# A change to a kernel

A Trainium2 kernel in Tile for eight cores. Each change is traced through the code before it is run; then its result is given, and at the end why.

## The inputs

From the reference program:

~~~python
kernel_name = 'mk_seq_postln_d1_jaxref_r8_49287e'
~~~

The reference program's inputs, by name, type and shape, before any split over the cores:

~~~text
L0_attn_hidden_states: bfloat16 [4, 512, 256]
L0_attn_w_qkv: bfloat16 [768, 256]
L0_attn_w_o: bfloat16 [256, 256]
L0_ffn_router_w: bfloat16 [256, 16]
L0_ffn_W1: bfloat16 [16, 256, 512]
L0_ffn_W2: bfloat16 [16, 512, 256]
~~~

## The kernel

This version passes the check below.

~~~python
import concourse.bass as bass
from concourse import mybir
AF = mybir.ActivationFunctionType
OP = mybir.AluOpType
BF = mybir.dt.bfloat16
F32 = mybir.dt.float32
AX = mybir.AxisListType
NH, NE, CAP, EPS = 16, 16, 64, 1e-5
def input_shard_spec():
    return {"L0_attn_hidden_states": (("core_a", "core_b"), None, None)}
def kernel(tc, ins, outs):
    nc = tc.nc
    x = ins["L0_attn_hidden_states"]
    wqkv, wo, rw = ins["L0_attn_w_qkv"], ins["L0_attn_w_o"], ins["L0_ffn_router_w"]
    W1, W2 = ins["L0_ffn_W1"], ins["L0_ffn_W2"]
    out = outs[0]
    import numpy as np
    mtab = np.zeros((2, 128, 2), np.float32)
    mtab[0, :, 1] = 1.0
    mtab[1, :, 0] = 1.0
    mdram = nc.inline_tensor(mtab, name="slot5_owner")
    PS = bass.MemoryType.PSUM
    from contextlib import ExitStack
    es = ExitStack()
    cst = es.enter_context(tc.tile_pool(name="cst", bufs=1))
    big = es.enter_context(tc.tile_pool(name="big", bufs=1))
    wk = es.enter_context(tc.tile_pool(name="wk", bufs=2))
    wq_sb = big.tile([128, 6, 256], BF, name="wq_sb")
    wq_v = wqkv.rearrange("(b p) h -> p b h", p=128)
    x_sb = big.tile([128, 4, 256], BF, name="x_sb")
    msk = cst.tile([128, 2], F32, name="msk")
    w1_sb = big.tile([128, NE, 2, 512], BF, name="w1_sb")
    w2_sb = big.tile([128, NE, 4, 256], BF, name="w2_sb")
    wo_sb = big.tile([128, 2, 256], BF, name="wo_sb")
    raug = cst.tile([128, 2, 17], BF, name="raug")
    nc.sync.dma_start(out=x_sb[:], in_=x[0].rearrange("(b p) h -> p b h", p=128))
    nc.scalar.dma_start(out=wq_sb[:, 0:4], in_=wq_v[:, 0:4])
    nc.sync.dma_start(out=wq_sb[:, 4:6], in_=wq_v[:, 4:6])
    nc.sync.dma_start(out=wo_sb[:], in_=wo.rearrange("(b p) h -> p b h", p=128))
    nc.sync.dma_start(out=raug[:, :, 0:16], in_=rw.rearrange("(b p) e -> p b e", p=128))
    for e0, e1 in ((0, 4), (4, 8), (8, 12), (12, 16)):
        nc.sync.dma_start(out=w1_sb[:, e0:e1], in_=W1[e0:e1].rearrange("e (b p) f -> p e b f", p=128))
    hs = nc.sync.partition_id() % 2
    nc.sync.dma_start(out=msk[:], in_=mdram[bass.ds(hs, 1), :, :].rearrange("o p c -> (o p) c"))
    for e0, e1 in ((0, 4), (4, 8), (8, 12), (12, 14), (14, 16)):
        nc.sync.dma_start(out=w2_sb[:, e0:e1], in_=W2[e0:e1].rearrange("e (b p) f -> p e b f", p=128))
    hv = nc.vector.partition_id() % 2
    ha = nc.scalar.partition_id() % 2
    hp_ = nc.tensor.partition_id() % 2
    nc.scalar.preload_act_table(AF.Exp)
    warm = cst.tile([128, 512], BF, name="warm")
    nc.vector.memset(warm[:], 0.0)
    ident = cst.tile([128, 128], BF, name="ident")
    nc.gpsimd.memset(ident[:], 1.0)
    nc.gpsimd.affine_select(out=ident[:], in_=ident[:], compare_op=OP.is_equal, fill=0.0, base=0,
                            pattern=[[-1, 128]], channel_multiplier=1)
    hmask = cst.tile([128, 8], F32, name="hmask")
    nc.gpsimd.memset(hmask[:], 0.25)
    nc.gpsimd.affine_select(out=hmask[:], in_=hmask[:], compare_op=OP.is_ge, fill=0.0, base=0,
                            pattern=[[-16, 8]], channel_multiplier=1)
    nc.gpsimd.affine_select(out=hmask[:], in_=hmask[:], compare_op=OP.is_ge, fill=0.0, base=15,
                            pattern=[[16, 8]], channel_multiplier=-1)
    causal = cst.tile([128, 128], BF, name="causal")
    nc.gpsimd.memset(causal[:], 1.0)
    nc.gpsimd.affine_select(out=causal[:], in_=causal[:], compare_op=OP.is_ge, fill=0.0, base=0,
                            pattern=[[1, 128]], channel_multiplier=-1)
    v_sb = big.tile([128, 4, NH, 17], BF, name="v_sb")
    nc.gpsimd.memset(v_sb[:, :, :, 16:17], 1.0)
    below = cst.tile([128, 128], BF, name="below")
    nc.gpsimd.memset(below[:], 1.0)
    nc.gpsimd.affine_select(out=below[:], in_=below[:], compare_op=OP.is_gt, fill=0.0, base=0,
                            pattern=[[1, 128]], channel_multiplier=-1)
    ones = cst.tile([128, 128], BF, name="ones")
    nc.gpsimd.memset(ones[:], 1.0)
    mhalf = cst.tile([128, 1], F32, name="mhalf")
    nc.gpsimd.memset(mhalf[:], -0.5)
    nc.gpsimd.memset(raug[:, :, 16:17], 1.0 / 256)
    slotno = cst.tile([128, CAP, NE], BF, name="slotno")
    nc.gpsimd.iota(slotno[:], pattern=[[1, CAP], [0, NE]], base=-256, channel_multiplier=0,
                   allow_small_or_imprecise_dtypes=True)
    wT = big.tile([128, 2, 768], BF, name="wT")
    xT = big.tile([128, 4, 2, 128], BF, name="xT")
    woM = big.tile([128, 2, 273], BF, name="woM")
    qm = big.tile([128, 2, 8, 256], BF, name="qm")
    qs = big.tile([128, 2, 256], BF, name="qs")
    kT = big.tile([128, 2, 512], BF, name="kT")
    v5 = big.tile([128, 2, NH * 17], BF, name="v5")
    csum = cst.tile([128, 16], F32, name="csum")
    at = big.tile([128, 2, 256], BF, name="at")
    atT = big.tile([128, 2, 2, 128], BF, name="atT")
    x1h = big.tile([128, 2, 256], BF, name="x1h")
    sel = big.tile([128, 2, CAP, NE], BF, name="sel")
    selw = big.tile([128, 2, CAP, NE], BF, name="selw")
    selT = big.tile([128, 2, 8, 128], BF, name="selT")
    xsT = big.tile([128, 2, NE, CAP], BF, name="xsT")
    hT = big.tile([128, NE, 4, CAP], BF, name="hT")
    y_sb = big.tile([128, 8, 256], BF, name="y_sb")
    fin = [big.tile([128, 256], BF, name=f"fin{a}") for a in range(2)]
    every = [big.tile([128, 8, 256], BF, name=f"every{a}") for a in range(2)]
    top = cst.tile([128, 2, NE], BF, name="top")
    ET = mybir.EngineType
    es.enter_context(tc.manual_schedule(engines={ET.PE, ET.Activation, ET.DVE, ET.Pool, ET.SP}))
    ps = es.enter_context(tc.tile_pool(name="ps", bufs=2, space=PS, reuse_waits="tile"))
    def bank(dt=F32, tag="m"):
        return ps.tile([128, 512 if dt == F32 else 1024], dt, name=tag, tag=tag)
    def double(dt=F32):
        return ps.tile([128, 1024 if dt == F32 else 2048], dt, name="sc", tag="sc")
    vcopy = nc.vector.tensor_copy
    acopy = nc.scalar.copy
    spare = bank(tag="o")
    def busy(n, cols=512):
        for _ in range(n):
            nc.tensor.matmul(spare[:, 0:cols], lhsT=warm[:, 0:128], rhs=warm[:, 0:cols])
    busy(6)
    o_ps = [ps.tile([128, NH, 17], F32, name="o", tag="o") for i in range(2)]
    def chunks(ap):
        return ap.rearrange("p d (b c) -> p d b c", c=128)
    def transposes(tv, src, blks):
        tv = tv.rearrange("p (d b c) -> p d b c", d=2, b=len(blks))
        for i, b in enumerate(blks):
            for d in range(2):
                nc.tensor.transpose(tv[:, d, i, :], src[:, b, d * 128:(d + 1) * 128], ident[:])
        return tv
    tx = double(BF)
    for b in range(4):
        for d in range(2):
            c0 = (b * 2 + d) * 128
            nc.tensor.transpose(tx[:, c0:c0 + 128], x_sb[:, b, d * 128:(d + 1) * 128], ident[:])
    def slot(eng, s, off):
        eng(xT[:, s].rearrange("p d c -> p (d c)"), tx[:, bass.ds(off, 256)])
    slot(vcopy, 0, hv * 256)
    slot(vcopy, 1, 768 - hv * 256)
    slot(acopy, 2, 256 - ha * 256)
    slot(acopy, 3, 512 - ha * 512)
    tw = double(BF)
    vcopy(chunks(wT[:])[:, :, 0:3:2], transposes(tw[:, 0:512], wq_sb, [0, 2]))
    acopy(chunks(wT[:])[:, :, 1:4:2], transposes(tw[:, 1024:1536], wq_sb, [1, 3]))
    def project(t):
        qk = double()
        for d in range(2):
            nc.tensor.matmul(qk[:, 0:256], lhsT=wT[:, d, t * 128:(t + 1) * 128], rhs=xT[:, 0:2, d, :],
                             start=(d == 0), stop=(d == 1))
        for s0 in (0, 2):
            for d in range(2):
                nc.tensor.matmul(qk[:, 512 + s0 * 128:768 + s0 * 128],
                                 lhsT=wT[:, d, 256 + t * 128:256 + (t + 1) * 128], rhs=xT[:, s0:s0 + 2, d, :],
                                 start=(d == 0), stop=(d == 1))
        return qk
    def heads(t, js, eng):
        for j in js:
            eng.tensor_scalar(out=qm[:, t, j, :], in0=qs[:, t, :], scalar1=hmask[:, j:j + 1], scalar2=None,
                              op0=OP.mult)
    KB = {"AA": 0, "BA": 0, "BB": 128, "BC": 256, "55": 384}
    VB = {"AA": 0, "BA": 0, "BB": 1, "BC": 2}
    units = [("AA", 0), ("55", 0), ("AA", 1), ("55", 1), ("BB", 0), ("BA", 0), ("BC", 0), ("BB", 1), ("BA", 1),
             ("BC", 1)]
    started = [False, False]
    scs, pts = {}, {}
    def scores(u):
        kind, t = units[u]
        sc = scs[u] = double()
        q0 = 128 - hp_ * 128 if kind == "55" else 0 if kind == "AA" else 128
        for g in range(2):
            nc.tensor.matmul(sc[:, g * 512:(g + 1) * 512], lhsT=kT[:, t, KB[kind]:KB[kind] + 128],
                             rhs=qm[:, t, 4 * g:4 * g + 4, bass.ds(q0, 128)])
    def expo(u, pieces=1):
        pt = pts[u] = wk.tile([128, 8, 128], BF, name="pt", bufs=4)
        pf = pt[:].rearrange("p j c -> p (j c)")
        n = 1024 // pieces
        for i in range(pieces):
            r = nc.scalar.activation(pf[:, i * n:(i + 1) * n], scs[u][:, i * n:(i + 1) * n], AF.Exp)
        return r
    def mask(u, eng):
        pt = pts[u]
        eng.tensor_tensor(out=pt[:], in0=pt[:], in1=causal[:, None, :].to_broadcast([128, 8, 128]), op=OP.mult)
    def pv(u, tiles=(0, 1)):
        kind, t = units[u]
        for a in tiles:
            if kind != "55" and a != (kind[0] == "B"):
                continue
            for j in range(8):
                hh = t * 8 + j
                v = v5[:, a, hh * 17:hh * 17 + 17] if kind == "55" else v_sb[:, VB[kind], hh, :]
                nc.tensor.matmul(o_ps[a][:, hh, :], lhsT=pts[u][:, j, :], rhs=v, start=not started[a],
                                 stop=(u == 3 + 6 * a), skip_group_check=True)
                started[a] = True
    qk0 = project(0)
    vcopy(qs[:, 0, :], qk0[:, 0:256])
    acopy(kT[:, 0, 0:256], qk0[:, 512:768])
    heads(0, range(4), nc.vector)
    acopy(kT[:, 0, 256:512], qk0[:, 768:1024])
    qk1 = project(1)
    heads(0, range(4, 8), nc.vector)
    tv = transposes(bank(BF)[:, 0:512], wq_sb, [4, 5])
    acopy(chunks(wT[:])[:, :, 4:6], tv)
    scores(0)
    expo(0, 2)
    mask(0, nc.gpsimd)
    vcopy(qs[:, 1, :], qk1[:, 0:256])
    vps = []
    for g in range(2):
        v_ps = bank()
        vps.append(v_ps)
        for i in range(2):
            for d in range(2):
                nc.tensor.matmul(v_ps[:, i * 256:(i + 1) * 256], lhsT=xT[:, 2 * g + i, d, :],
                                 rhs=wT[:, d, 512:768], start=(d == 0), stop=(d == 1))
    scores(1)
    expo(1)
    acopy(kT[:, 1, :], qk1[:, 512:1024])
    heads(1, range(4), nc.vector)
    heads(1, range(4, 8), nc.vector)
    for g in range(2):
        vcopy(v_sb[:, 2 * g:2 * g + 2, :, 0:16], vps[g][:].rearrange("p (b h c) -> p b h c", b=2, h=NH))
    for i in range(2):
        nc.vector.tensor_scalar(out=v5[:, i, :], in0=v_sb[:, 3].rearrange("p h c -> p (h c)"),
                                scalar1=msk[:, i:i + 1], scalar2=None, op0=OP.mult)
    scores(2)
    expo(2)
    mask(2, nc.gpsimd)
    pv(0)
    scores(3)
    expo(3)
    pv(1)
    tv = transposes(bank(BF)[:, 0:512], wo_sb, [0, 1])
    vcopy(chunks(woM[:, :, 0:256]), tv)
    m_ps = bank()
    for t in range(2):
        for o in range(2):
            nc.tensor.matmul(m_ps[:, t * 17:(t + 1) * 17], lhsT=wo_sb[:, o, t * 128:(t + 1) * 128],
                             rhs=raug[:, o, :], start=(o == 0), stop=(o == 1))
    for o in range(2):
        nc.tensor.matmul(m_ps[:, 64:80], lhsT=ones[:], rhs=raug[:, o, 0:16], start=(o == 0), stop=(o == 1))
    vcopy(woM[:, :, 256:273], m_ps[:, 0:34].rearrange("p (t c) -> p t c", t=2))
    vcopy(csum[:], m_ps[:, 64:80])
    def stats(src):
        st = wk.tile([128, 6], F32, name="st")
        nc.vector.bn_stats(st[:], src)
        mv = wk.tile([128, 2], F32, name="mv")
        nc.vector.bn_aggr(mv[:], st[:])
        ve = wk.tile([128, 1], F32, name="ve")
        nc.vector.tensor_scalar_add(ve[:], mv[:, 1:2], EPS)
        rstd = wk.tile([128, 1], F32, name="rstd", bufs=4)
        nc.gpsimd.tensor_tensor(out=rstd[:], in0=ve[:], in1=mhalf[:], op=OP.pow)
        return mv, rstd
    def shift(mv, rstd):
        nb = wk.tile([128, 1], F32, name="nb", bufs=4)
        nc.vector.scalar_tensor_tensor(out=nb[:], in0=mv[:, 0:1], scalar=-1.0, in1=rstd[:], op0=OP.mult, op1=OP.mult)
        return nb
    def attn_out(a, t):
        rec = wk.tile([128, 8, 1], F32, name="rec")
        nc.vector.reciprocal(rec[:], o_ps[a][:, t * 8:t * 8 + 8, 16:17])
        nc.vector.tensor_tensor(out=at[:, a, t * 128:(t + 1) * 128].rearrange("p (h c) -> p h c", h=8),
                                in0=o_ps[a][:, t * 8:t * 8 + 8, 0:16], in1=rec[:].to_broadcast([128, 8, 16]),
                                op=OP.mult)
    def attn_turn(a, t):
        tp = bank(BF)
        nc.tensor.transpose(tp[:, 0:128], at[:, a, t * 128:(t + 1) * 128], ident[:])
        vcopy(atT[:, a, t, :], tp[:, 0:128])
    def base(a):
        mm = bank()
        blk = 3 - hp_ if a else hp_
        nc.tensor.matmul(mm[:, 0:256], lhsT=ident[:], rhs=x_sb[:, bass.ds(blk, 1), :], start=True, stop=False,
                         skip_group_check=True)
        for d in range(2):
            nc.tensor.matmul(mm[:, 256:273], lhsT=xT[:, a, d, :], rhs=raug[:, d, :], start=False, stop=False,
                             skip_group_check=True)
        return mm
    def oproj(a, t, mm):
        nc.tensor.matmul(mm[:, 0:273], lhsT=atT[:, a, t, :], rhs=woM[:, t, :], start=False, stop=(t == 1),
                         skip_group_check=True)
    def route(a, mm):
        st = wk.tile([128, 6], F32, name="st")
        lg = wk.tile([128, NE], F32, name="lg")
        v8 = wk.tile([128, 8], F32, name="v8")
        nc.vector.scalar_tensor_tensor(out=lg[:], in0=csum[:], scalar=mm[:, 272:273], in1=mm[:, 256:272],
                                       op0=OP.mult, op1=OP.subtract, reverse1=True)
        nc.vector.max(v8[:], lg[:])
        nc.vector.tensor_scalar(out=top[:, a, :], in0=lg[:], scalar1=v8[:, 1:2], scalar2=None, op0=OP.is_ge)
        rp = bank()
        nc.tensor.matmul(rp[:, 0:16], lhsT=below[:], rhs=top[:, a, :], start=True, stop=(a == 0))
        if a:
            nc.tensor.matmul(rp[:, 0:16], lhsT=ones[:], rhs=top[:, 0, :], start=False, stop=True)
        mv, rstd = stats(mm[:, 0:256])
        rr = wk.tile([128, NE], BF, name="rr")
        nc.vector.scalar_tensor_tensor(out=rr[:], in0=top[:, a, :], scalar=-256.0, in1=rp[:, 0:16],
                                       op0=OP.mult, op1=OP.add)
        return dict(lg=lg, v8=v8, rstd=rstd, mv=mv, rr=rr)
    def select(a, st, g):
        e = slice(g * 8, g * 8 + 8)
        nc.vector.tensor_tensor(out=sel[:, a, :, e], in0=slotno[:, :, e],
                                in1=st["rr"][:, None, e].to_broadcast([128, CAP, 8]), op=OP.is_equal)
    def normed(a, mm, st, eng):
        if eng is nc.scalar:
            nb = shift(st["mv"], st["rstd"])
            nc.scalar.activation(x1h[:, a, :], mm[:, 0:256], AF.Identity, bias=nb[:], scale=st["rstd"][:])
        else:
            nc.vector.tensor_scalar(out=x1h[:, a, :], in0=mm[:, 0:256], scalar1=st["mv"][:, 0:1],
                                    scalar2=st["rstd"][:], op0=OP.subtract, op1=OP.mult)
    def weigh(a, st):
        g = wk.tile([128, 2], F32, name="g")
        v8, lg = st["v8"], st["lg"]
        nc.vector.tensor_tensor(out=g[:, 0:1], in0=v8[:, 0:1], in1=v8[:, 1:2], op=OP.subtract)
        nc.vector.tensor_tensor(out=g[:, 0:1], in0=g[:, 0:1], in1=st["rstd"][:], op=OP.mult)
        nc.scalar.activation(g[:, 0:1], g[:, 0:1], AF.Tanh, scale=0.5)
        nc.vector.tensor_scalar(out=g[:, 1:2], in0=g[:, 0:1], scalar1=-0.5, scalar2=0.5, op0=OP.mult, op1=OP.add)
        wt = wk.tile([128, NE], F32, name="wt")
        nc.vector.tensor_scalar(out=wt[:], in0=lg[:], scalar1=v8[:, 0:1], scalar2=g[:, 0:1],
                                op0=OP.is_ge, op1=OP.mult)
        wb = wk.tile([128, NE], BF, name="wb")
        nc.vector.scalar_tensor_tensor(out=wb[:], in0=top[:, a, :], scalar=g[:, 1:2], in1=wt[:],
                                       op0=OP.mult, op1=OP.add)
        nc.vector.tensor_tensor(out=selw[:, a], in0=sel[:, a], in1=wb[:, None, :].to_broadcast([128, CAP, NE]),
                                op=OP.mult)
    def turn(a):
        tp = bank(BF)
        for pr in range(8):
            for i in range(2):
                nc.tensor.transpose(tp[i * 64:(i + 1) * 64, pr * 128:(pr + 1) * 128], selw[:, a, :, 2 * pr + i],
                                    ident[:])
        vcopy(selT[:, a].rearrange("p q t -> p (q t)"), tp[:])
    scores(4)
    pv(2)
    pv(3)
    expo(4)
    mmA = base(0)
    attn_out(0, 0)
    mask(4, nc.vector)
    attn_turn(0, 0)
    attn_out(0, 1)
    scores(5)
    attn_turn(0, 1)
    oproj(0, 0, mmA)
    oproj(0, 1, mmA)
    pv(4)
    expo(5)
    stA = route(0, mmA)
    scores(6)
    pv(5)
    expo(6)
    select(0, stA, 0)
    select(0, stA, 1)
    normed(0, mmA, stA, nc.vector)
    scores(7)
    expo(7)
    pv(6)
    mask(7, nc.vector)
    attn_out(1, 0)
    scores(8)
    expo(8)
    mmB = base(1)
    attn_turn(1, 0)
    oproj(1, 0, mmB)
    pv(7)
    weigh(0, stA)
    scores(9)
    expo(9)
    nc.scalar.preload_act_table(AF.Silu)
    pv(8)
    pv(9)
    spare2 = spare
    attn_out(1, 1)
    gp = [double() for g in range(2)]
    def gather(g, a):
        for d in range(2):
            nc.tensor.matmul(gp[g][:, d * 512:(d + 1) * 512], lhsT=x1h[:, a, d * 128:(d + 1) * 128],
                             rhs=sel[:, a, :, 8 * g:8 * g + 8].rearrange("p c e -> p e c"),
                             start=(a == 0), stop=(a == 1))
    attn_turn(1, 1)
    oproj(1, 1, mmB)
    gather(0, 0)
    gather(1, 0)
    stB = route(1, mmB)
    select(1, stB, 0)
    normed(1, mmB, stB, nc.scalar)
    select(1, stB, 1)
    for g in range(2):
        gather(g, 1)
        for d in range(2):
            (acopy if d == 0 else vcopy)(xsT[:, d, 8 * g:8 * g + 8, :].rearrange("p e c -> p (e c)"),
                                         gp[g][:, d * 512:(d + 1) * 512])
        if g == 0:
            weigh(1, stB)
    def up(pp):
        hp = double()
        for i in range(4):
            e = pp * 4 + i
            for f in range(4):
                c0 = (i * 4 + f) * CAP
                for d in range(2):
                    nc.tensor.matmul(hp[:, c0:c0 + CAP], lhsT=w1_sb[:, e, d, f * 128:(f + 1) * 128],
                                     rhs=xsT[:, d, e, :], start=(d == 0), stop=(d == 1))
            if i % 2:
                nc.scalar.activation(hT[:, e - 1:e + 1].rearrange("p e f c -> p (e f c)"),
                                     hp[:, (i - 1) * 256:(i + 1) * 256], AF.Silu)
    def down(pp):
        yp = bank(tag="o")
        for q in range(2):
            pr = pp * 2 + q
            for f in range(4):
                for i in range(2):
                    nc.tensor.matmul(yp[i * 64:(i + 1) * 64, q * 256:(q + 1) * 256],
                                     lhsT=hT[:, pr * 2 + i, f, :], rhs=w2_sb[:, pr * 2 + i, f, :],
                                     start=(f == 0), stop=(f == 3), skip_group_check=True)
            (vcopy if q else acopy)(y_sb[:, pr, :], yp[:, q * 256:(q + 1) * 256])
    for pp in range(4):
        up(pp)
    turn(0)
    turn(1)
    for pp in range(4):
        down(pp)
    cp = double()
    for a in range(2):
        cv = cp[:, a * 512:a * 512 + 256]
        nc.tensor.matmul(cv, lhsT=ident[:], rhs=x1h[:, a, :], start=True, stop=False)
        for pr in range(8):
            nc.tensor.matmul(cv, lhsT=selT[:, a, pr, :], rhs=y_sb[:, pr, :], start=False, stop=(pr == 7))
    s0 = stats(cp[:, 0:256])
    s1 = stats(cp[:, 512:768])
    nb = shift(*s1)
    nc.scalar.activation(fin[1][:], cp[:, 512:768], AF.Identity, bias=nb[:], scale=s1[1][:])
    nc.vector.tensor_scalar(out=fin[0][:], in0=cp[:, 0:256], scalar1=s0[0][:, 0:1], scalar2=s0[1][:],
                            op0=OP.subtract, op1=OP.mult)
    with tc.collective(replica_groups=[list(range(8))], shared_outs=[e[:] for e in every], sems=2) as cc:
        for a in range(2):
            n = cc.remote_dma_broadcast_einops(every[a][:], fin[a][:], remote_sem=cc.sems[a], repeat="R p f -> S p R f")
        for a in range(2):
            cc.wait_inc(cc.sems[a], n, acquire=[every[a][:]])
    for a in range(2):
        ev = every[a][:].rearrange("p (b h) f -> p b h f", h=2)
        for hh in range(2):
            blk = hh if a == 0 else 3 - hh
            eng = nc.sync if hh == 0 else nc.scalar
            eng.dma_start(out=out[:, blk * 128:(blk + 1) * 128, :].rearrange("b p f -> p b f"), in_=ev[:, :, hh, :])
    es.close()
~~~

## The check

Each version is built for the chip and then run in the instruction-level simulator with its race detector on. The run must end, and the outputs must be finite and agree with the reference within bounds. A version can fail by a data race, a semaphore race, a deadlock, NaN or inf, wrong values, a read of memory that it has not written, or a refusal by the build. The simulator fills memory that was never written with NaN and refuses most reads of bytes that still belong to an earlier tile. Tile gives a tile its slot at its first write; tiles of one tag take their slots in the order in which the code first writes them, while other ready work may be reordered; a deadlock over slots is found when the kernel is built. The race detector takes semaphore waits and drains, with what follows from them, as order. Queue order serves between TensorE's matmuls and transposes, except in the row-tile case below; on another engine it does not order a compute instruction's write after an earlier compute instruction's read, whatever the distance. It also counts as data races, when nothing orders them, two engines on one PSUM bank and 32-partition quadrant, reads included; two matmuls from different row tiles of one tiling mode into one bank and quadrant; and two Pool instructions in which different Q7 cores both read or both write the same 16 partitions, the cores being counted from each operand's start partition. A wait on an engine's compute instruction covers its earlier compute instructions. Most reads of SBUF or PSUM bytes last written under another tensor's name are refused, padding included.

## Change 1, to the kernel above

~~~diff
--- before.py
+++ after.py
@@ -14,11 +14,6 @@
     wqkv, wo, rw = ins["L0_attn_w_qkv"], ins["L0_attn_w_o"], ins["L0_ffn_router_w"]
     W1, W2 = ins["L0_ffn_W1"], ins["L0_ffn_W2"]
     out = outs[0]
-    import numpy as np
-    mtab = np.zeros((2, 128, 2), np.float32)
-    mtab[0, :, 1] = 1.0
-    mtab[1, :, 0] = 1.0
-    mdram = nc.inline_tensor(mtab, name="slot5_owner")
     PS = bass.MemoryType.PSUM
     from contextlib import ExitStack
     es = ExitStack()
@@ -40,8 +35,6 @@
     nc.sync.dma_start(out=raug[:, :, 0:16], in_=rw.rearrange("(b p) e -> p b e", p=128))
     for e0, e1 in ((0, 4), (4, 8), (8, 12), (12, 16)):
         nc.sync.dma_start(out=w1_sb[:, e0:e1], in_=W1[e0:e1].rearrange("e (b p) f -> p e b f", p=128))
-    hs = nc.sync.partition_id() % 2
-    nc.sync.dma_start(out=msk[:], in_=mdram[bass.ds(hs, 1), :, :].rearrange("o p c -> (o p) c"))
     for e0, e1 in ((0, 4), (4, 8), (8, 12), (12, 14), (14, 16)):
         nc.sync.dma_start(out=w2_sb[:, e0:e1], in_=W2[e0:e1].rearrange("e (b p) f -> p e b f", p=128))
     hv = nc.vector.partition_id() % 2
@@ -50,6 +43,11 @@
     nc.scalar.preload_act_table(AF.Exp)
     warm = cst.tile([128, 512], BF, name="warm")
     nc.vector.memset(warm[:], 0.0)
+    par = cst.tile([128, 2], F32, name="par")
+    nc.vector.memset(par[:, 0:1], 0.0)
+    nc.vector.memset(par[:, 1:2], 1.0)
+    nc.vector.tensor_copy(msk[:, 0:1], par[:, bass.ds(hv, 1)])
+    nc.vector.tensor_copy(msk[:, 1:2], par[:, bass.ds(1 - hv, 1)])
     ident = cst.tile([128, 128], BF, name="ident")
     nc.gpsimd.memset(ident[:], 1.0)
     nc.gpsimd.affine_select(out=ident[:], in_=ident[:], compare_op=OP.is_equal, fill=0.0, base=0,
@@ -64,6 +62,10 @@
     nc.gpsimd.memset(causal[:], 1.0)
     nc.gpsimd.affine_select(out=causal[:], in_=causal[:], compare_op=OP.is_ge, fill=0.0, base=0,
                             pattern=[[1, 128]], channel_multiplier=-1)
+    cbias = cst.tile([128, 4, 128], BF, name="cbias")
+    nc.gpsimd.memset(cbias[:], 0.0)
+    nc.gpsimd.affine_select(out=cbias[:], in_=cbias[:], compare_op=OP.is_ge, fill=-1e30, base=0,
+                            pattern=[[0, 4], [1, 128]], channel_multiplier=-1)
     v_sb = big.tile([128, 4, NH, 17], BF, name="v_sb")
     nc.gpsimd.memset(v_sb[:, :, :, 16:17], 1.0)
     below = cst.tile([128, 128], BF, name="below")
@@ -100,7 +102,8 @@
     top = cst.tile([128, 2, NE], BF, name="top")
     ET = mybir.EngineType
     es.enter_context(tc.manual_schedule(engines={ET.PE, ET.Activation, ET.DVE, ET.Pool, ET.SP}))
-    ps = es.enter_context(tc.tile_pool(name="ps", bufs=2, space=PS, reuse_waits="tile"))
+    ps_es = ExitStack()
+    ps = ps_es.enter_context(tc.tile_pool(name="ps", bufs=2, space=PS, reuse_waits="tile"))
     def bank(dt=F32, tag="m"):
         return ps.tile([128, 512 if dt == F32 else 1024], dt, name=tag, tag=tag)
     def double(dt=F32):
@@ -112,6 +115,7 @@
         for _ in range(n):
             nc.tensor.matmul(spare[:, 0:cols], lhsT=warm[:, 0:128], rhs=warm[:, 0:cols])
     busy(6)
+    spare_bf = bank(BF, tag="o")
     o_ps = [ps.tile([128, NH, 17], F32, name="o", tag="o") for i in range(2)]
     def chunks(ap):
         return ap.rearrange("p d (b c) -> p d b c", c=128)
@@ -158,18 +162,27 @@
     scs, pts = {}, {}
     def scores(u):
         kind, t = units[u]
-        sc = scs[u] = double()
+        if u == 0:
+            h0, h1 = bank(), bank()
+            scs[u] = [h0[:], h1[:]]
+            halves = scs[u]
+        else:
+            sc = double()
+            scs[u] = [sc[:]]
+            halves = [sc[:, 0:512], sc[:, 512:1024]]
         q0 = 128 - hp_ * 128 if kind == "55" else 0 if kind == "AA" else 128
         for g in range(2):
-            nc.tensor.matmul(sc[:, g * 512:(g + 1) * 512], lhsT=kT[:, t, KB[kind]:KB[kind] + 128],
-                             rhs=qm[:, t, 4 * g:4 * g + 4, bass.ds(q0, 128)])
-    def expo(u, pieces=1):
+            nc.tensor.matmul(halves[g], lhsT=kT[:, t, KB[kind]:KB[kind] + 128],
+                             rhs=qm[:, t, 4 * g:4 * g + 4, bass.ds(q0, 128)], start=True, stop=(kind != "AA"))
+            if kind == "AA":
+                nc.tensor.matmul(halves[g], lhsT=ident[:], rhs=cbias[:].rearrange("p j c -> p (j c)"),
+                                 start=False, stop=True)
+    def expo(u):
         pt = pts[u] = wk.tile([128, 8, 128], BF, name="pt", bufs=4)
         pf = pt[:].rearrange("p j c -> p (j c)")
-        n = 1024 // pieces
-        for i in range(pieces):
-            r = nc.scalar.activation(pf[:, i * n:(i + 1) * n], scs[u][:, i * n:(i + 1) * n], AF.Exp)
-        return r
+        n = 1024 // len(scs[u])
+        for i, piece in enumerate(scs[u]):
+            nc.scalar.activation(pf[:, i * n:(i + 1) * n], piece, AF.Exp)
     def mask(u, eng):
         pt = pts[u]
         eng.tensor_tensor(out=pt[:], in0=pt[:], in1=causal[:, None, :].to_broadcast([128, 8, 128]), op=OP.mult)
@@ -186,17 +199,25 @@
                 started[a] = True
     qk0 = project(0)
     vcopy(qs[:, 0, :], qk0[:, 0:256])
+    def ahead(t, j, qk):
+        nc.scalar.mul(qm[:, t, j, :], qk[:, 0:256], hmask[:, j:j + 1])
+    ahead(0, 4, qk0)
+    ahead(0, 5, qk0)
+    heads(0, range(4), nc.vector)
     acopy(kT[:, 0, 0:256], qk0[:, 512:768])
-    heads(0, range(4), nc.vector)
+    qk1 = project(1)
+    scores(0)
+    ahead(0, 6, qk0)
+    ahead(0, 7, qk0)
     acopy(kT[:, 0, 256:512], qk0[:, 768:1024])
-    qk1 = project(1)
-    heads(0, range(4, 8), nc.vector)
-    tv = transposes(bank(BF)[:, 0:512], wq_sb, [4, 5])
-    acopy(chunks(wT[:])[:, :, 4:6], tv)
-    scores(0)
-    expo(0, 2)
-    mask(0, nc.gpsimd)
+    tv = transposes(spare_bf[:, 0:512], wq_sb, [4, 5])
+    expo(0)
+    vcopy(chunks(wT[:])[:, :, 4:6], tv)
     vcopy(qs[:, 1, :], qk1[:, 0:256])
+    scores(1)
+    expo(1)
+    acopy(kT[:, 1, :], qk1[:, 512:1024])
+    heads(1, range(8), nc.vector)
     vps = []
     for g in range(2):
         v_ps = bank()
@@ -205,19 +226,13 @@
             for d in range(2):
                 nc.tensor.matmul(v_ps[:, i * 256:(i + 1) * 256], lhsT=xT[:, 2 * g + i, d, :],
                                  rhs=wT[:, d, 512:768], start=(d == 0), stop=(d == 1))
-    scores(1)
-    expo(1)
-    acopy(kT[:, 1, :], qk1[:, 512:1024])
-    heads(1, range(4), nc.vector)
-    heads(1, range(4, 8), nc.vector)
+    scores(2)
+    expo(2)
     for g in range(2):
         vcopy(v_sb[:, 2 * g:2 * g + 2, :, 0:16], vps[g][:].rearrange("p (b h c) -> p b h c", b=2, h=NH))
     for i in range(2):
         nc.vector.tensor_scalar(out=v5[:, i, :], in0=v_sb[:, 3].rearrange("p h c -> p (h c)"),
                                 scalar1=msk[:, i:i + 1], scalar2=None, op0=OP.mult)
-    scores(2)
-    expo(2)
-    mask(2, nc.gpsimd)
     pv(0)
     scores(3)
     expo(3)
@@ -238,9 +253,9 @@
         nc.vector.bn_stats(st[:], src)
         mv = wk.tile([128, 2], F32, name="mv")
         nc.vector.bn_aggr(mv[:], st[:])
+        rstd = wk.tile([128, 1], F32, name="rstd", bufs=4)
         ve = wk.tile([128, 1], F32, name="ve")
         nc.vector.tensor_scalar_add(ve[:], mv[:, 1:2], EPS)
-        rstd = wk.tile([128, 1], F32, name="rstd", bufs=4)
         nc.gpsimd.tensor_tensor(out=rstd[:], in0=ve[:], in1=mhalf[:], op=OP.pow)
         return mv, rstd
     def shift(mv, rstd):
@@ -270,18 +285,17 @@
         nc.tensor.matmul(mm[:, 0:273], lhsT=atT[:, a, t, :], rhs=woM[:, t, :], start=False, stop=(t == 1),
                          skip_group_check=True)
     def route(a, mm):
-        st = wk.tile([128, 6], F32, name="st")
         lg = wk.tile([128, NE], F32, name="lg")
         v8 = wk.tile([128, 8], F32, name="v8")
+        mv, rstd = stats(mm[:, 0:256])
         nc.vector.scalar_tensor_tensor(out=lg[:], in0=csum[:], scalar=mm[:, 272:273], in1=mm[:, 256:272],
                                        op0=OP.mult, op1=OP.subtract, reverse1=True)
         nc.vector.max(v8[:], lg[:])
         nc.vector.tensor_scalar(out=top[:, a, :], in0=lg[:], scalar1=v8[:, 1:2], scalar2=None, op0=OP.is_ge)
         rp = bank()
-        nc.tensor.matmul(rp[:, 0:16], lhsT=below[:], rhs=top[:, a, :], start=True, stop=(a == 0))
         if a:
-            nc.tensor.matmul(rp[:, 0:16], lhsT=ones[:], rhs=top[:, 0, :], start=False, stop=True)
-        mv, rstd = stats(mm[:, 0:256])
+            nc.tensor.matmul(rp[:, 0:16], lhsT=ones[:], rhs=top[:, 0, :], start=True, stop=False)
+        nc.tensor.matmul(rp[:, 0:16], lhsT=below[:], rhs=top[:, a, :], start=(a == 0), stop=True)
         rr = wk.tile([128, NE], BF, name="rr")
         nc.vector.scalar_tensor_tensor(out=rr[:], in0=top[:, a, :], scalar=-256.0, in1=rp[:, 0:16],
                                        op0=OP.mult, op1=OP.add)
@@ -312,8 +326,7 @@
                                        op0=OP.mult, op1=OP.add)
         nc.vector.tensor_tensor(out=selw[:, a], in0=sel[:, a], in1=wb[:, None, :].to_broadcast([128, CAP, NE]),
                                 op=OP.mult)
-    def turn(a):
-        tp = bank(BF)
+    def turn(a, tp):
         for pr in range(8):
             for i in range(2):
                 nc.tensor.transpose(tp[i * 64:(i + 1) * 64, pr * 128:(pr + 1) * 128], selw[:, a, :, 2 * pr + i],
@@ -358,8 +371,8 @@
     nc.scalar.preload_act_table(AF.Silu)
     pv(8)
     pv(9)
-    spare2 = spare
     attn_out(1, 1)
+    spare = bank(tag="o")
     gp = [double() for g in range(2)]
     def gather(g, a):
         for d in range(2):
@@ -367,60 +380,58 @@
                              rhs=sel[:, a, :, 8 * g:8 * g + 8].rearrange("p c e -> p e c"),
                              start=(a == 0), stop=(a == 1))
     attn_turn(1, 1)
+    gather(0, 0)
     oproj(1, 1, mmB)
-    gather(0, 0)
     gather(1, 0)
+    busy(1)
     stB = route(1, mmB)
+    turn(0, bank(BF))
     select(1, stB, 0)
     normed(1, mmB, stB, nc.scalar)
     select(1, stB, 1)
+    busy(4)
     for g in range(2):
         gather(g, 1)
         for d in range(2):
             (acopy if d == 0 else vcopy)(xsT[:, d, 8 * g:8 * g + 8, :].rearrange("p e c -> p (e c)"),
                                          gp[g][:, d * 512:(d + 1) * 512])
-        if g == 0:
-            weigh(1, stB)
-    def up(pp):
-        hp = double()
-        for i in range(4):
-            e = pp * 4 + i
+    weigh(1, stB)
+    ps_es.close()
+    ps = es.enter_context(tc.tile_pool(name="ps2", bufs=8, space=PS, reuse_waits="tile"))
+    def up(pr):
+        hp = bank(tag="b")
+        for i in range(2):
+            e = pr * 2 + i
             for f in range(4):
                 c0 = (i * 4 + f) * CAP
                 for d in range(2):
                     nc.tensor.matmul(hp[:, c0:c0 + CAP], lhsT=w1_sb[:, e, d, f * 128:(f + 1) * 128],
                                      rhs=xsT[:, d, e, :], start=(d == 0), stop=(d == 1))
-            if i % 2:
-                nc.scalar.activation(hT[:, e - 1:e + 1].rearrange("p e f c -> p (e f c)"),
-                                     hp[:, (i - 1) * 256:(i + 1) * 256], AF.Silu)
-    def down(pp):
-        yp = bank(tag="o")
-        for q in range(2):
-            pr = pp * 2 + q
-            for f in range(4):
-                for i in range(2):
-                    nc.tensor.matmul(yp[i * 64:(i + 1) * 64, q * 256:(q + 1) * 256],
-                                     lhsT=hT[:, pr * 2 + i, f, :], rhs=w2_sb[:, pr * 2 + i, f, :],
-                                     start=(f == 0), stop=(f == 3), skip_group_check=True)
-            (vcopy if q else acopy)(y_sb[:, pr, :], yp[:, q * 256:(q + 1) * 256])
-    for pp in range(4):
-        up(pp)
-    turn(0)
-    turn(1)
-    for pp in range(4):
-        down(pp)
-    cp = double()
+        nc.scalar.activation(hT[:, 2 * pr:2 * pr + 2].rearrange("p e f c -> p (e f c)"), hp[:], AF.Silu)
+    def down(pr):
+        yp = bank(tag="b")
+        for f in range(4):
+            for i in range(2):
+                nc.tensor.matmul(yp[i * 64:(i + 1) * 64, 0:256],
+                                 lhsT=hT[:, pr * 2 + i, f, :], rhs=w2_sb[:, pr * 2 + i, f, :],
+                                 start=(f == 0), stop=(f == 3), skip_group_check=True)
+        (vcopy if pr % 2 else acopy)(y_sb[:, pr, :], yp[:, 0:256])
+    for pr in range(8):
+        up(pr)
+    turn(1, bank(BF, tag="b"))
+    for pr in range(8):
+        down(pr)
+    cps = []
     for a in range(2):
-        cv = cp[:, a * 512:a * 512 + 256]
-        nc.tensor.matmul(cv, lhsT=ident[:], rhs=x1h[:, a, :], start=True, stop=False)
+        cp = bank(tag="b")
+        cps.append(cp)
+        nc.tensor.matmul(cp[:, 0:256], lhsT=ident[:], rhs=x1h[:, a, :], start=True, stop=False)
         for pr in range(8):
-            nc.tensor.matmul(cv, lhsT=selT[:, a, pr, :], rhs=y_sb[:, pr, :], start=False, stop=(pr == 7))
-    s0 = stats(cp[:, 0:256])
-    s1 = stats(cp[:, 512:768])
-    nb = shift(*s1)
-    nc.scalar.activation(fin[1][:], cp[:, 512:768], AF.Identity, bias=nb[:], scale=s1[1][:])
-    nc.vector.tensor_scalar(out=fin[0][:], in0=cp[:, 0:256], scalar1=s0[0][:, 0:1], scalar2=s0[1][:],
-                            op0=OP.subtract, op1=OP.mult)
+            nc.tensor.matmul(cp[:, 0:256], lhsT=selT[:, a, pr, :], rhs=y_sb[:, pr, :], start=False, stop=(pr == 7))
+    ss = [stats(cps[a][:, 0:256]) for a in range(2)]
+    for a in range(2):
+        nb = shift(*ss[a])
+        nc.scalar.activation(fin[a][:], cps[a][:, 0:256], AF.Identity, bias=nb[:], scale=ss[a][1][:])
     with tc.collective(replica_groups=[list(range(8))], shared_outs=[e[:] for e in every], sems=2) as cc:
         for a in range(2):
             n = cc.remote_dma_broadcast_einops(every[a][:], fin[a][:], remote_sem=cc.sems[a], repeat="R p f -> S p R f")
~~~

### Trace

1. Hunks in order.
- The `mtab`/`mdram`/`hs` table and its DMA into `msk` go. `par` [128,2] F32 and two vector copies fill `msk` instead.
- `cbias` [128,4,128] BF is built on Pool.
- `ps` moves into `ps_es`. `spare_bf` is a new tile of tag "o".
- `scores` unit 0 uses two "m" banks. "AA" units add a `cbias` matmul, and the masks of units 0 and 2 go.
- `ahead` writes `qm[:, t, j, :]` from ScalarE. The block from `project(0)` to `scores(2)` is reordered.
- `stats`, `route` and `turn` are reordered or take an argument. `spare` is rebound and `busy` calls are added.
- `ps_es.close()` is followed by `ps2`, 8 slots of tag "b". `up`, `down` and the combine go per bank, and `fin` is made wholly on ScalarE.

2. Does `msk` keep its values? The old row 0 was (0, 1) and row 1 was (1, 0). With hv = 0, `par[:, bass.ds(hv, 1)]` gives 0 and `par[:, bass.ds(1 - hv, 1)]` gives 1. With hv = 1 they give 1 and 0. Both columns of `par` are memset before the copies. The values match, and Tile tracks the same-engine read after write.

3. `cbias`: the predicate is column minus partition >= 0, so keys on partitions and queries on columns keep 0 in the causal half and take -1e30 elsewhere. This is the same shape of condition as `causal`. The matmul with `ident` adds it over 4·128 = 512 columns, one bank, into a group opened with `start=True`. The exponential of about -1e30 is 0, so replacing the multiplication by the mask is sound. `ident` and `cbias` are BF and are written before `scores(0)`.

4. Tag "o", two slots, in order of first write: `spare` by `busy(6)`, `spare_bf` by the transposes of `wq_sb` blocks 4 and 5, `o_ps[0]` by `pv(0)`, `o_ps[1]` by `pv(1)`, and then the new `spare` by `busy(1)`. `o_ps[0]` takes the first slot after `busy(6)`. `o_ps[1]` takes the second after `vcopy(chunks(wT[:])[:, :, 4:6], tv)`, which stands before `pv(1)`. The new `spare` needs `o_ps[0]` finished: its last matmul is in `pv(3)` and its last read is `attn_out(0, 1)`, both earlier. No cycle appears. `busy` looks up `spare` when called, so the rebinding serves it.

5. Tag "sc", two slots of two banks: `tx`, `tw`, `qk0`, `qk1`, then `scores(1)`. `scores(1)` takes the slot of `qk0`, whose readers are `vcopy(qs[:, 0, :]...)`, four `ahead` calls and two `acopy` calls. All of these come earlier and none waits on `scores(1)`. Tag "m": `h0` and `h1`, then `v_ps` twice, which need `expo(0)`, also earlier. Slots close here.

6. Who writes what `scores(0)` reads? Unit 0 is `("AA", 0)`, so t = 0 and q0 = 0. The stationary operand is `kT[:, 0, 0:128]`, written by `acopy(kT[:, 0, 0:256], qk0[:, 512:768])` before the call.

For the moving operand, g = 0 reads `qm[:, 0, 0:4, 0:128]`, written by `heads(0, range(4), nc.vector)`, which is before the call. g = 1 reads `qm[:, 0, 4:8, 0:128]`, that is j = 4, 5, 6 and 7.

7. The new order of the code is: `ahead(0, 4, qk0)`, `ahead(0, 5, qk0)`, `heads(0, range(4), nc.vector)`, `acopy(kT[:, 0, 0:256]...)`, `qk1 = project(1)`, `scores(0)`, `ahead(0, 6, qk0)`, `ahead(0, 7, qk0)`.

Are j = 6 and 7 written anywhere before? The old `heads(0, range(4, 8), nc.vector)` is removed. `qm` has no memset; it is only `big.tile([128, 2, 8, 256], BF, name="qm")`. The remaining writers of t = 0 are `heads` for 0..3 and `ahead` for 4..7. `heads(1, range(8), nc.vector)` writes t = 1 only. So at `scores(0)` the planes j = 6 and 7 have no writer yet.

8. Could a reordering save it? Dependencies are taken from the traced order, so the matmul of g = 1 comes before the two writes. `ahead(0, 6)` and `ahead(0, 7)` are held as writes after that read, rather than serving as its producers. With PE and Activation under `manual_schedule` no line moves them ahead either. The matmul therefore reads 2·128 columns of `qm` on all 128 partitions that nothing has written. The read is ordered against the later writes, so this is not a race and not a wait cycle.

9. What follows from it: `h1` columns 256..511 would become NaN, since those bytes hold the NaN fill. `expo(0)` would carry it into `pt` planes 6 and 7, and `pv(0)` into heads 6 and 7 of `o_ps[0]`. NaN downstream is a consequence of the unwritten read.

10. Remaining places, briefly. Units 1 and later of t = 0 run after `ahead(0, 7)`, so their reads are covered. In `route`, swapping the `ones` and `below` matmuls keeps the sum, with `start` on the first for each a. `turn(0, bank(BF))` reads `selw[:, 0]` after `weigh(0, stA)` and finds the slot of `rp` free after `rr`.

`up` fills c0 from 0 to 448, plus 64, which is 512 columns and one bank. `down` and `cp` use 256 columns. Eight slots of one bank fit the eight banks of PSUM that the Trainium skill gives, once `ps` is closed. `nc.scalar.mul` takes a [128,1] per-partition factor from SBUF, which the Trainium skill allows as a ScalarE scale pointer.

11. Weighing: no build refusal or slot cycle was found. The read of `qm[:, 0, 6:8, 0:128]` by `scores(0)` precedes its only writers on every schedule, and is met early in the run. NaN in the values comes only through that read, so the forecast is the unwritten read first, with NaN as the neighbouring reading.

Verdict before the run: it reads memory that it has not written, or goes out of bounds (chance of passing: 3 in 100).

### Result

The version read memory that it had not written, or went out of bounds.

~~~text
concourse.bass_interp.WorkerFailure: Worker process crashed during simulation: 1 (exit code 1), 2 (exit code 1), 3 (exit code 1), 4 (exit code 1), 5 (exit code 1), 6 (exit code 1), 7 (exit code 1), 8 (exit code 1)
Worker 1 raised RuntimeError: Attempt to read data for sbuf tensor qm_168 (id: 27) accessed memory that's partially uninitialized
(The other workers' errors are in this exception's `raised`, and on stderr.)
~~~

## Trying a fix

Steps 6 to 8 found this fault. The `qm_168` of the message is `qm`, and its partly uninitialized part is planes 6 and 7 of t = 0. The repair here is to trace `scores(0)` after `ahead(0, 7, qk0)`, their last writer; later `scores` calls are already covered.

~~~diff
--- before.py
+++ after.py
@@ -207,7 +207,7 @@
     acopy(kT[:, 0, 0:256], qk0[:, 512:768])
     qk1 = project(1)
-    scores(0)
     ahead(0, 6, qk0)
     ahead(0, 7, qk0)
+    scores(0)
     acopy(kT[:, 0, 256:512], qk0[:, 768:1024])
     tv = transposes(spare_bf[:, 0:512], wq_sb, [4, 5])
~~~

All eight planes of `qm[:, 0]` are now written before `scores(0)` reads them. The two `ahead` calls wait only on `qk0` and `hmask`, so ScalarE and TensorE form no wait cycle, and no slot is requested in another order. The remaining risk is a second fault that the crash hid, chiefly in the change from `ps` to `ps2` or in the `cbias` sums; on reading, both hold. Chance of passing: 88 in 100.

The patched version passed the check.

The run confirms that the order was the fault; the patched version was not run on a chip. The patch cures it: all eight planes have a writer before `scores(0)` reads them. It gives up only the place of `scores(0)` ahead of the last two `ahead` calls. The matmul of g = 1 reads planes 4 to 7 in one instruction and so must wait for both calls in any correct order; the matmul of g = 0 reads planes 0 to 3 and needs neither. No other place needs mending. The other hunks passed together; none was tested alone.

## Why change 1 failed

The rule comes from the check: a version can fail by a read of memory that it has not written. Dependencies follow the order of the code, so a write that stands after a read waits for it instead of feeding it. In the kernel before the change, `heads(0, range(4, 8), nc.vector)` stood ahead of `scores(0)` and protected it.

A chip would be harmed too (not run): by the code, the matmul would multiply whatever bytes those planes held, and heads 6 and 7 of unit 0 would be wrong.

The trace in hindsight. The forecast was right. Step 7 decided it, by listing the writers of `qm` for t = 0, and step 8 excluded a rescue by reordering. The count in step 8 holds, and so do the columns in step 9. The patched version, with only `scores(0)` moved, settles the doubts over `msk`, `cbias`, the "o", "sc" and "m" slots and the move to `ps2` as far as the check goes.

To carry over. When a change splits a producer loop over several calls and moves a consumer up among them, list each plane that the consumer's slice reads and find its writer above that call in the code.
